# Rework of the final gather-and-add stage, the time at which the expert registers are loaded, and the place of the hidden-split in the vector engine's step loop

A Trainium2 kernel in raw Bass, reviewed for correctness before it was run.

## The reference

~~~python
import numpy as np
import jax
import jax.numpy as jnp
def _softmax(x, axis=-1):
    return jax.nn.softmax(x, axis=axis)
def _gelu(x):
    return jax.nn.gelu(x, approximate=True)
def _silu(x):
    return jax.nn.silu(x)
def _sigmoid(x):
    return jax.nn.sigmoid(x)
def _layernorm(x, axis=-1, eps=1e-05):
    m = jnp.mean(x, axis=axis, keepdims=True)
    v = jnp.var(x, axis=axis, keepdims=True)
    return (x - m) / jnp.sqrt(v + eps)
def _scatter_add(tgt, idx, src, axis=0):
    return tgt.at[idx].add(src)
def _segment_sum(src, seg, n):
    return jax.ops.segment_sum(src, seg, n)
kernel_name = 'mk_xattn_ffn_d1_seqx_r8_2b48e6'
def setup_inputs(seed: int=0):
    np.random.seed(seed)
    _w = jnp.asarray
    def _rec_inputs():
        import jax
        import jax.numpy as jnp
        _rk = jax.random.key(seed)
        x = -0.000125 + 0.9999 * jax.random.normal(jax.random.fold_in(_rk, 1), (4, 256, 256), jnp.float32)
        _lenS = 256 - jax.random.randint(jax.random.fold_in(_rk, 7), (4,), 0, max(1, 256 // 4) + 1, jnp.int32)
        _lenS2 = 256 - jax.random.randint(jax.random.fold_in(_rk, 8), (4,), 0, max(1, 256 // 4) + 1, jnp.int32)
        itok_BxS_13_99985 = jax.random.randint(jax.random.fold_in(_rk, 11), (4, 256), 13, 99986, jnp.int32)
        _ctx_2048P = jax.random.normal(jax.random.fold_in(_rk, 12), (4, 16, 256), jnp.float32)
        _ctx_2048c = jax.random.dirichlet(jax.random.fold_in(_rk, 512), 0.3 * jnp.ones((16,), jnp.float32), (4, 256))
        _ctx_2048t = jnp.einsum('bsk,bkd->bsd', _ctx_2048c, _ctx_2048P)
        _ctx_2048t = _ctx_2048t * jax.lax.rsqrt(jnp.mean(jnp.square(_ctx_2048t)) + 1e-12) * 0.953939
        ctx_2048 = 6.82029e-06 + 0.0200006 * (_ctx_2048t + 0.3 * jax.random.normal(jax.random.fold_in(_rk, 612), (4, 256, 256), jnp.float32))
        return (x, itok_BxS_13_99985, ctx_2048)
    x, itok_BxS_13_99985, ctx_2048 = _rec_inputs()
    def _L0_xattn_setup():
        import jax, jax.numpy as jnp
        import numpy as np
        B, S, D = (4, 512, 256)
        E = 4
        F = 1024 // E
        VOCAB = 12500
        key = jax.random.key(seed)
        k1, k2, k3, k4, k5 = jax.random.split(key, 5)
        hidden_states = jax.random.normal(k1, (B, S, D), dtype=jnp.float32)
        token_ids = jax.random.randint(k2, (B, S), 0, VOCAB, dtype=jnp.int64)
        Wg = jax.random.normal(k3, (E, F, D), dtype=jnp.float32) * 0.02
        Wu = jax.random.normal(k4, (E, F, D), dtype=jnp.float32) * 0.02
        Wd = jax.random.normal(k5, (E, D, F), dtype=jnp.float32) * 0.02
        return {'hidden_states': hidden_states, 'token_ids': token_ids, 'Wg': Wg, 'Wu': Wu, 'Wd': Wd}
    _L0_xattn_all = _L0_xattn_setup()
    _L0_xattn_in = {k: v for k, v in _L0_xattn_all.items() if k in ()}
    del _L0_xattn_all
    def _L0_ffn_setup():
        import jax, jax.numpy as jnp
        import numpy as np
        B, T, C = (2, 128, 256)
        E, TOPK = (8, 2)
        F_MOE = 176
        F_SHARED = 704
        key = jax.random.key(seed)
        ks = jax.random.split(key, 9)
        s = 0.02
        return {'x': jax.random.normal(ks[0], (B, T, C), dtype=jnp.float32), 'gate_w': jax.random.normal(ks[1], (E, C), dtype=jnp.float32) * s, 'expert_fc1': jax.random.normal(ks[2], (E, F_MOE, C), dtype=jnp.float32) * s, 'expert_fc2': jax.random.normal(ks[3], (E, F_MOE, C), dtype=jnp.float32) * s, 'expert_proj': jax.random.normal(ks[4], (E, C, F_MOE), dtype=jnp.float32) * s, 'shared_fc1': jax.random.normal(ks[5], (F_SHARED, C), dtype=jnp.float32) * s, 'shared_fc2': jax.random.normal(ks[6], (F_SHARED, C), dtype=jnp.float32) * s, 'shared_proj': jax.random.normal(ks[7], (C, F_SHARED), dtype=jnp.float32) * s, 'shared_gate_w': jax.random.normal(ks[8], (1, C), dtype=jnp.float32) * s}
    _L0_ffn_all = _L0_ffn_setup()
    _L0_ffn_in = {k: v for k, v in _L0_ffn_all.items() if k in ('gate_w', 'expert_fc1', 'expert_fc2', 'expert_proj', 'shared_fc1', 'shared_fc2', 'shared_proj', 'shared_gate_w')}
    del _L0_ffn_all
    return {'x': x, 'itok_BxS_13_99985': itok_BxS_13_99985, 'ctx_2048': ctx_2048, 'L0_ffn_gate_w': _L0_ffn_in['gate_w'], 'L0_ffn_expert_fc1': _L0_ffn_in['expert_fc1'], 'L0_ffn_expert_fc2': _L0_ffn_in['expert_fc2'], 'L0_ffn_expert_proj': _L0_ffn_in['expert_proj'], 'L0_ffn_shared_fc1': _L0_ffn_in['shared_fc1'], 'L0_ffn_shared_fc2': _L0_ffn_in['shared_fc2'], 'L0_ffn_shared_proj': _L0_ffn_in['shared_proj'], 'L0_ffn_shared_gate_w': _L0_ffn_in['shared_gate_w']}
def reference(x, itok_BxS_13_99985, ctx_2048, L0_ffn_gate_w, L0_ffn_expert_fc1, L0_ffn_expert_fc2, L0_ffn_expert_proj, L0_ffn_shared_fc1, L0_ffn_shared_fc2, L0_ffn_shared_proj, L0_ffn_shared_gate_w):
    import jax
    import jax.numpy as jnp
    def _L0_xattn_ref(hidden_states, token_ids, Wg, Wu, Wd):
        import jax, jax.numpy as jnp
        import numpy as np
        B, S, D = (4, 512, 256)
        E = 4
        F = 1024 // E
        VOCAB = 12500
        tokens_per_expert = VOCAB // E
        tid = jnp.clip(token_ids, 0, VOCAB - 1)
        expert_ids = jnp.minimum(tid // tokens_per_expert, E - 1)
        out = jnp.zeros_like(hidden_states)
        for e in range(E):
            g = jax.nn.silu(jnp.einsum('bsd,fd->bsf', hidden_states, Wg[e]))
            u = jnp.einsum('bsd,fd->bsf', hidden_states, Wu[e])
            y = jnp.einsum('bsf,df->bsd', g * u, Wd[e])
            out = jnp.where((expert_ids == e)[..., None], y, out)
        return out
    def _L0_ffn_ref(x, gate_w, expert_fc1, expert_fc2, expert_proj, shared_fc1, shared_fc2, shared_proj, shared_gate_w):
        import jax, jax.numpy as jnp
        import numpy as np
        B, T, C = (2, 128, 256)
        E, TOPK = (8, 2)
        F_MOE = 176
        F_SHARED = 704
        b, t, c = x.shape
        xf = x.reshape(-1, c)
        n = xf.shape[0]
        router = xf @ gate_w.T
        probs = jax.nn.softmax(router.astype(jnp.float32), axis=1).astype(x.dtype)
        top_p, top_i = jax.lax.top_k(probs, TOPK)
        combine = jnp.zeros((n, E), dtype=x.dtype).at[jnp.arange(n)[:, None], top_i].set(top_p)
        h1 = jnp.einsum('nc,efc->enf', xf, expert_fc1)
        h2 = jnp.einsum('nc,efc->enf', xf, expert_fc2)
        h = jax.nn.silu(h1) * h2
        out_e = jnp.einsum('enf,ecf->enc', h, expert_proj)
        y = jnp.einsum('ne,enc->nc', combine, out_e)
        s1 = xf @ shared_fc1.T
        s2 = xf @ shared_fc2.T
        shared = jax.nn.silu(s1) * s2 @ shared_proj.T
        y = y + jax.nn.sigmoid(xf @ shared_gate_w.T) * shared
        return y.reshape(b, t, c)
    x = x + _L0_xattn_ref(_layernorm(x, axis=-1), itok_BxS_13_99985, ctx_2048, ctx_2048, ctx_2048)
    x = x + _L0_ffn_ref(_layernorm(x, axis=-1), L0_ffn_gate_w, L0_ffn_expert_fc1, L0_ffn_expert_fc2, L0_ffn_expert_proj, L0_ffn_shared_fc1, L0_ffn_shared_fc2, L0_ffn_shared_proj, L0_ffn_shared_gate_w)
    return x
_drawn_inputs = setup_inputs
def setup_inputs(seed=0):
    import zlib
    import numpy as np
    out = dict(_drawn_inputs(seed))
    spreads = {}
    factors = {'L0_ffn_gate_w': 8.0,
     'L0_ffn_expert_fc1': 8.0,
     'L0_ffn_expert_fc2': 8.0,
     'L0_ffn_expert_proj': 8.0,
     'L0_ffn_shared_fc1': 3.984,
     'L0_ffn_shared_fc2': 3.964,
     'L0_ffn_shared_proj': 3.954,
     'L0_ffn_shared_gate_w': 8.0}
    for name, (base, spread) in spreads.items():
        noise = np.random.default_rng([zlib.crc32(name.encode()), seed]).standard_normal(out[name].shape)
        drawn = base * np.exp(spread * noise) if base else spread * noise
        out[name] = jnp.asarray(drawn.astype(out[name].dtype))
    for name, factor in factors.items():
        out[name] = (out[name] * factor).astype(out[name].dtype)
    return out
~~~

## The kernel before

This version passed the check below.

~~~python
from contextlib import ExitStack
import concourse.bass as bass
from concourse import mybir
ALU = mybir.AluOpType
ACT = mybir.ActivationFunctionType
AX = mybir.AxisListType
F32 = mybir.dt.float32
F32R = mybir.dt.float32r
BF16 = mybir.dt.bfloat16
I32 = mybir.dt.int32
U32 = mybir.dt.uint32
P = 128
D = 256
KD = D // P
TOK = 1024
NT = TOK // P
HALF = 512
TH = HALF // P
E1 = 4
F1 = 256
VOCAB = 12500
E2 = 8
F2 = 176
FS = 704
NJ1 = E1 * F1 // P
NJS = -(-FS // P)
WT = 3 * D
NB = F2 // 2
WU = KD * 2 * F2
WD = 2 * D
WX = WU + WD
NX = 2 * TOK // P + E2 - 1
ROW = D + 2
OOB = 4096.0
GW = 16
NG = 10
EPS = 1e-5
LAG = {"u1": 3, "us": 2}
RING = max(LAG.values()) + 1
NSTAGE = 3
CH = 4
LOADS = [(c, min(CH, NX - c)) for c in range(0, NX, CH)]
def schedule():
    h1 = [("u1", 0, j) for j in range(NJ1)], [("u1", 1, j) for j in range(NJ1)]
    sh = [("us", 0, j) for j in range(NJS)], [("us", 1, j) for j in range(NJS)]
    return ([("t", 0, 0)] + h1[0][:1] + [("t", 1, 0)] + h1[0][1:] + h1[1][:6] + [("t", 0, 0)] + h1[1][6:]
            + sh[0][:1] + [("r", 0, 0)] + sh[0][1:4] + [("t", 1, 0)] + sh[0][4:5] + [("r", 1, 0)] + sh[0][5:]
            + [("p", 0, 0)] + sh[1])
STEPS = schedule()
UNITS = [i for i, s in enumerate(STEPS) if s[0][0] == "u"]
T_STEPS = [i for i, s in enumerate(STEPS) if s[0] == "t"]
P_STEP = STEPS.index(("p", 0, 0))
def ends_group(u):
    kind, _, j = STEPS[UNITS[u]]
    return j % (F1 // P) == F1 // P - 1 if kind == "u1" else j == NJS - 1
GROUP_END = [u for u in range(len(UNITS)) if ends_group(u)]
NG1 = 2 * E1
def downs():
    after, u, lag = [], 0, 0
    for i, (kind, _, _) in enumerate(STEPS):
        lag = LAG.get(kind, lag)
        end = len(UNITS) if i == len(STEPS) - 1 else sum(s + lag <= i for s in UNITS)
        after.append(list(range(u, max(u, end))))
        u = max(u, end)
    return after
DOWNS = downs()
def group_of(u):
    return sum(ends_group(v) for v in range(u))
def first_of_group(u):
    return u == 0 or ends_group(u - 1)
def t_index(i):
    return sum(s[0] == "t" for s in STEPS[:i])
NSTG = E1 + NJS + E2
FIRST = 2
SPLIT_UNITS = [0, 2, 3, 5, 6, 8, 9, 11, 12, 14, 16, 17, 18, 19, 20, 21]
SPLITS = {UNITS[u]: FIRST + k for k, u in enumerate(SPLIT_UNITS)}
NORM_STEP = {n: next(i for i, d in enumerate(DOWNS) if GROUP_END[E1 * (n - 1) - 1] in d) for n in (2, 3)}
def program(nc, x, ids, ctx_t, ws, wx, gate, out):
    with ExitStack() as ctx:
        def sb(name, shape, dt):
            return ctx.enter_context(nc.sbuf_tensor(name, shape, dt))
        def sem(name):
            return ctx.enter_context(nc.semaphore(name))
        w_hi = sb("w_hi", [P, E2 * WX], F32R)
        w_lo = sb("w_lo", [P, E2 * WX], F32R)
        W1 = E1 * KD * F1
        w1_hi, w1_lo = [w[:, E2 * WX - W1:].rearrange("p (e k f) -> p e k f", e=E1, k=KD) for w in (w_hi, w_lo)]
        wx_hi, wx_lo = [w[:].rearrange("p (e c) -> p e c", e=E2) for w in (w_hi, w_lo)]
        ws_hi = sb("ws_hi", [P, NJS, WT], F32R)
        ws_lo = sb("ws_lo", [P, NJS, WT], F32R)
        g_raw = sb("g_raw", [P, KD, NG], F32)
        g_hi = sb("g_hi", [P, KD, NG], F32R)
        g_lo = sb("g_lo", [P, KD, NG], F32R)
        stage = sb("stage", [P, NSTAGE, WX], F32)
        xs = sb("xs", [P, NT, D], F32)
        xn = sb("xn", [P, NT, ROW], F32)
        xt_hi = sb("xt_hi", [P, KD, TOK], F32R)
        xt_lo = sb("xt_lo", [P, KD, TOK], F32R)
        idt = sb("idt", [P, NT], I32)
        eid = sb("eid", [P, NT], F32)
        mask = sb("mask", [P, E1, NT], F32)
        work = sb("work", [P, 4, HALF], F32)
        sg = work[:, 0:2]
        hf = work[:, 2:4]
        h_hi = sb("h_hi", [P, RING, HALF], F32R)
        h_lo = sb("h_lo", [P, RING, HALF], F32R)
        xr = sb("xr", [P, 2, CH, ROW], F32)
        xp_hi, xp_lo = [a[:, :, 0:D].rearrange("p r (k n) -> p r k n", k=KD) for a in (h_hi, h_lo)]
        hp_hi, hp_lo = [a[0:NB, :, D:2 * D].rearrange("p r (b n) -> p r b n", b=2) for a in (h_hi, h_lo)]
        sp_ = sb("sp_", [P, 2, F2], F32)
        hp = sb("hp", [P, 2, F2], F32)
        yp = sb("yp", [P, 3, D], F32)
        fill = sb("fill", [P, ROW], F32)
        ident = sb("ident", [P, P], F32)
        iota8 = sb("iota8", [P, E2], F32)
        iota_j = sb("iota_j", [P, NX, E2], F32)
        upper = sb("upper", [P, P], BF16)
        ones = sb("ones", [P, P], BF16)
        ones8 = sb("ones8", [P, E2], F32)
        half_neg = sb("half_neg", [P, TH], F32)
        st = sb("st", [P, NT, 6], F32)
        mv = sb("mv", [P, NT, 2], F32)
        ve = sb("ve", [P, NT], F32)
        rstd = sb("rstd", [P, NT], F32)
        logit = sb("logit", [P, NT, NG], F32)
        lg = sb("lg", [P, NT, E2], F32)
        ee = sb("ee", [P, NT, E2], F32)
        eg = sb("eg", [P, NT], F32)
        gs = sb("gs", [P, NT], F32)
        es = sb("es", [P, NT], F32)
        m8 = sb("m8", [P, NT, 8], F32)
        top = sb("top", [P, NT, 2], F32)
        i8 = sb("i8", [P, NT, 8], U32)
        i8f = sb("i8f", [P, NT, 8], F32)
        prob = sb("prob", [P, NT, 2], F32)
        first = sb("first", [P, NT], F32)
        second = sb("second", [P, NT], F32)
        wt = sb("wt", [P, NT, 2], F32)
        tmp = sb("tmp", [P, NT, 2], F32)
        oh = sb("oh", [P, 2, NT, E2], F32)
        chosen = sb("chosen", [P, NT, E2], BF16)
        n_i = sb("n_i", [P, E2], I32)
        n_t = sb("n_t", [P, E2], F32)
        end_t = sb("end_t", [P, E2], F32)
        start = sb("start", [P, E2], F32)
        place_e = sb("place_e", [P, NT, E2], F32)
        place_f = sb("place_f", [P, 2, NT], F32)
        place = sb("place", [P, 2, NT], I32)
        past = sb("past", [P, NX, E2], F32)
        te = sb("te", [P, NX], F32)
        te2 = sb("te2", [P, NX], F32)
        te_i = sb("te_i", [P, NX], I32)
        row = sb("row", [P, NX], I32)
        slot = [[ctx.enter_context(nc.psum_tensor(f"slot{i}_{b}", [P, HALF], F32)) for b in range(3)]
                for i in range(2)]
        yb = [ctx.enter_context(nc.psum_tensor(f"y{b}", [P, 2, D], F32)) for b in range(TH // 2)]
        ybanks = [yb, [slot[i][2][:].rearrange("p (t d) -> p t d", t=2) for i in range(2)]]
        rows_in = nc.dram_tensor("rows_in", (NX * P, ROW), F32).ap()
        rows_out = nc.dram_tensor("rows_out", (2 * TOK, D), F32).ap()
        x_in = [sem(f"x_in{q}") for q in range(NT // 2)]
        g_in = sem("g_in")
        ids_in = sem("ids_in")
        stage_in = [sem(f"stage_in{i}") for i in range(NSTAGE)]
        consts = sem("consts")
        fill_ok = sem("fill_ok")
        filled = sem("filled")
        lo_ok = sem("lo_ok")
        whi_ok = sem("whi_ok")
        ghi_ok = sem("ghi_ok")
        g_ok = sem("g_ok")
        ve_ok = sem("ve_ok")
        rstd_ok = sem("rstd_ok")
        xn_ok = sem("xn_ok")
        z_ok = sem("z_ok")
        drained = sem("drained")
        thi_ok = sem("thi_ok")
        silu_ok = sem("silu_ok")
        hhi_ok = sem("hhi_ok")
        hlo_ok = sem("hlo_ok")
        down_ok = sem("down_ok")
        y_free = sem("y_free")
        lg_ok = sem("lg_ok")
        exp_ok = sem("exp_ok")
        chosen_ok = sem("chosen_ok")
        place_ok = sem("place_ok")
        tiles_ok = sem("tiles_ok")
        sent = sem("sent")
        rows_ok = [sem(f"rows_ok{i}") for i in range(2)]
        xt_ok = sem("xt_ok")
        xhi_ok = sem("xhi_ok")
        xlo_ok = sem("xlo_ok")
        up_ok = sem("up_ok")
        sp_ok = sem("sp_ok")
        hp_ok = sem("hp_ok")
        ht_ok = sem("ht_ok")
        hphi_ok = sem("hphi_ok")
        hplo_ok = sem("hplo_ok")
        yd_ok = sem("yd_ok")
        yp_ok = sem("yp_ok")
        row_ok = sem("row_ok")
        back = [sem(f"back{i}") for i in range(3)]
        pair_in = [sem(f"pair_in{i}") for i in range(3)]
        chain = sem("chain")
        out_ok = sem("out_ok")
        stored = sem("stored")
        xf = x.rearrange("(t p) d -> p t d", p=P)
        of = out.rearrange("(t p) d -> p t d", p=P)
        LATE = NSTG - -(-W1 // WX)
        def stage_views(n):
            raw = stage[:, n % NSTAGE]
            if n < E1:
                raw = raw[:, 0:KD * F1].rearrange("p (k f) -> p k f", k=KD)
                return ctx_t[:, n], raw, w1_hi[:, n], w1_lo[:, n]
            if n < E1 + NJS:
                j = n - E1
                return ws[j], raw[:, 0:WT], ws_hi[:, j], ws_lo[:, j]
            e = n - E1 - NJS
            return wx[e], raw, wx_hi[:, e], wx_lo[:, e]
        def pair_buf(q):
            return stage[:, q % 3, 0:4 * D].rearrange("p (t c) -> p t c", t=2)
        def split_done(eng, n):
            eng.wait_ge(lo_ok, n + 1)
        block = ctx.enter_context(nc.Block())
        @block.sync
        def _(sp):
            for q in range(NT // 2):
                sp.dma_start(xs[:, 2 * q:2 * q + 2], xf[:, 2 * q:2 * q + 2]).then_inc(x_in[q], 16)
            for n in range(NSTG):
                if n >= NSTAGE:
                    split_done(sp, n - NSTAGE)
                src, dst, _, _ = stage_views(n)
                sp.dma_start(dst, src).then_inc(stage_in[n % NSTAGE], 16)
                if n == 0:
                    sp.dma_start(idt[:], ids).then_inc(ids_in, 16)
                if n == 1:
                    sp.dma_start(g_raw[:], gate).then_inc(g_in, 16)
                if n == 3:
                    sp.wait_ge(fill_ok, 2)
                    sp.dma_start(rows_in.rearrange("(j p) c -> p j c", p=P),
                                 fill[:].unsqueeze(1).broadcast_to([P, NX, ROW])).then_inc(filled, 16)
            sp.wait_ge(sent, 16 * 2 * NT)
            for c, (j0, nj) in enumerate(LOADS):
                if c >= 2:
                    sp.wait_ge(xt_ok, LOADS[c - 1][0])
                    sp.wait_ge(row_ok, LOADS[c - 1][0])
                sp.dma_start(xr[:, c % 2, 0:nj], rows_in.rearrange("(j p) c -> p j c", p=P)[:, j0:j0 + nj])\
                    .then_inc(rows_ok[c % 2], 16)
            for i in range(3):
                sp.wait_ge(back[i], 16 * len(range(i, NX, 3)))
            pairs = rows_out.rearrange("(t p k) d -> p t (k d)", p=P, k=2)
            for q in range(NT // 2):
                if q >= 3:
                    sp.wait_ge(out_ok, 2 * (q - 2))
                sp.dma_start(pair_buf(q), pairs[:, 2 * q:2 * q + 2]).then_inc(pair_in[q % 3], 16)
            for q in range(NT // 2):
                sp.wait_ge(out_ok, 2 * q + 2)
                sp.dma_start(of[:, 2 * q:2 * q + 2], xs[:, 2 * q:2 * q + 2]).then_inc(stored, 16)
            sp.wait_ge(stored, 16 * NT // 2)
        @block.gpsimd
        def _(pool):
            nc.gpsimd.memset(half_neg[:], -0.5)
            nc.gpsimd.memset(ident[:], 0.0)
            nc.gpsimd.memset(ones8[:], 1.0)
            nc.gpsimd.memset(ones[:], 1.0)
            nc.gpsimd.memset(upper[:], 1.0)
            nc.gpsimd.memset(fill[:, 0:D], 0.0).then_inc(fill_ok, 1)
            nc.gpsimd.memset(fill[:, D:ROW], OOB).then_inc(fill_ok, 1)
            nc.gpsimd.iota(iota8[:], pattern=[[1, E2]], base=0, channel_multiplier=0,
                           allow_small_or_imprecise_dtypes=True)
            nc.gpsimd.iota(iota_j[:], pattern=[[1, NX], [0, E2]], base=0, channel_multiplier=0,
                           allow_small_or_imprecise_dtypes=True)
            nc.gpsimd.iota(xn[:, :, D], pattern=[[2 * P, NT]], base=0, channel_multiplier=2,
                           allow_small_or_imprecise_dtypes=True).then_inc(consts, 1)
            pool.wait_ge(consts, 1)
            nc.gpsimd.affine_select(out=ident[:], in_=ident[:], compare_op=ALU.not_equal, fill=1.0,
                                    base=0, pattern=[[-1, P]], channel_multiplier=1)
            nc.gpsimd.affine_select(out=upper[:], in_=upper[:], compare_op=ALU.is_gt, fill=0.0, base=0,
                                    pattern=[[1, P]], channel_multiplier=-1).then_inc(consts, 1)
            def rstds(n):
                t = TH * (n % 2)
                pool.wait_ge(ve_ok, n + 1)
                nc.gpsimd.tensor_tensor(rstd[:, t:t + TH], ve[:, t:t + TH], half_neg[:],
                                        ALU.pow).then_inc(rstd_ok, 1)
            def split_lo(n):
                _, raw, hi, lo = stage_views(n)
                pool.wait_ge(whi_ok, n + 1)
                nc.gpsimd.tensor_tensor(lo, raw, hi.bitcast(F32), ALU.subtract).then_inc(lo_ok, 1)
            rstds(0)
            rstds(1)
            for n in range(FIRST):
                split_lo(n)
            for i in range(len(STEPS)):
                for n in (2, 3):
                    if i == NORM_STEP[n]:
                        rstds(n)
                if i in SPLITS:
                    split_lo(SPLITS[i])
            pool.wait_ge(place_ok, 1)
            pool.wait_ge(filled, 16)
            for t in range(NT):
                for k in range(2):
                    nc.gpsimd.indirect_dma_start(
                        out=rows_in, out_offset=bass.IndirectOffsetOnAxis(ap=place[:, k, t:t + 1].bitcast(U32), axis=0),
                        in_=xn[:, t], in_offset=None).then_inc(sent, 16)
            for j in range(NX):
                pool.wait_ge(yp_ok, j + 1)
                pool.wait_ge(row_ok, j + 1)
                nc.gpsimd.indirect_dma_start(
                    out=rows_out, out_offset=bass.IndirectOffsetOnAxis(ap=row[:, j:j + 1].bitcast(U32), axis=0),
                    in_=yp[:, j % 3], in_offset=None, bounds_check=2 * TOK - 1, oob_is_err=False)\
                    .then_inc(back[j % 3], 16)
        @block.scalar
        def _(act):
            def split_hi(n):
                _, raw, hi, _ = stage_views(n)
                if n == LATE:
                    act.wait_ge(down_ok, 2 * NJ1)
                act.wait_ge(stage_in[n % NSTAGE], 16 * (n // NSTAGE + 1))
                nc.scalar.copy(hi, raw).then_inc(whi_ok, 1)
            split_hi(0)
            u = 0
            pending = []
            def split_h(v):
                act.wait_ge(drained, UNITS[v] + 1)
                if v >= RING:
                    act.wait_ge(down_ok, v - RING + 1)
                nc.scalar.copy(h_hi[:, v % RING], hf[:, v % 2]).then_inc(hhi_ok, 1)
            for i, (kind, h, j) in enumerate(STEPS):
                s = slot[i % 2]
                act.wait_ge(z_ok, i + 1)
                if kind == "t":
                    n = t_index(i)
                    cols = slice(h * HALF, (h + 1) * HALF)
                    for k in range(KD):
                        nc.scalar.copy(xt_hi[:, k, cols], s[k][:]).then_inc(thi_ok, 1)
                    if n == 0:
                        split_hi(1)
                elif kind[0] == "u":
                    if u >= 2:
                        act.wait_ge(drained, UNITS[u - 2] + 1)
                    nc.scalar.activation(sg[:, u % 2], s[0][:], ACT.Silu).then_inc(silu_ok, 1)
                    pending.append(u)
                    u += 1
                if len(pending) > 1 or (pending and kind in "trp"):
                    split_h(pending.pop(0))
                if i in SPLITS:
                    split_hi(SPLITS[i])
                if i == P_STEP - 1:
                    act.wait_ge(lg_ok, 1)
                    nc.scalar.activation(ee[:], lg[:], ACT.Exp)
                    nc.scalar.activation(top[:], tmp[:], ACT.Exp)
                    nc.scalar.activation(eg[:], logit[:, :, E2], ACT.Exp, scale=-1.0).then_inc(exp_ok, 1)
                if i == T_STEPS[1]:
                    act.wait_ge(g_in, 16)
                    nc.scalar.copy(g_hi[:], g_raw[:]).then_inc(ghi_ok, 1)
            for v in pending:
                split_h(v)
            def rows_hi(j):
                act.wait_ge(xt_ok, j + 1)
                if j >= 3:
                    act.wait_ge(up_ok, j - 2)
                nc.scalar.copy(xp_hi[:, j % 3], slot[j % 2][0][:, 0:D].rearrange("p (k n) -> p k n", k=KD))\
                    .then_inc(xhi_ok, 1)
            def gate_silu(j):
                act.wait_ge(up_ok, j + 1)
                if j >= 2:
                    act.wait_ge(hp_ok, j - 1)
                nc.scalar.activation(sp_[:, j % 2], slot[j % 2][1][:, 0:F2], ACT.Silu).then_inc(sp_ok, 1)
            def hidden_hi(j):
                act.wait_ge(ht_ok, j + 1)
                if j >= 3:
                    act.wait_ge(yd_ok, j - 2)
                nc.scalar.copy(hp_hi[:, j % 3], slot[j % 2][2][0:NB, 0:D].rearrange("p (b n) -> p b n", b=2))\
                    .then_inc(hphi_ok, 1)
            act.wait_ge(down_ok, len(UNITS))
            rows_hi(0)
            rows_hi(1)
            for j in range(NX + 1):
                if j < NX:
                    gate_silu(j)
                if j + 2 < NX:
                    rows_hi(j + 2)
                if j:
                    hidden_hi(j - 1)
        @block.vector
        def _(dve):
            links = [0]
            def link(ins):
                links[0] += 1
                ins.then_inc(chain, 1)
                dve.wait_ge(chain, links[0])
            def statistics(n):
                t0 = TH * (n % 2)
                for t in range(t0, t0 + TH):
                    if n < 2 and t % 2 == 0:
                        dve.wait_ge(x_in[t // 2], 16)
                    last = nc.vector.bn_stats(st[:, t], xs[:, t])
                link(last)
                for t in range(t0, t0 + TH):
                    last = nc.vector.bn_aggr(mv[:, t], st[:, t])
                link(last)
                nc.vector.tensor_scalar(ve[:, t0:t0 + TH], mv[:, t0:t0 + TH, 1], EPS, None,
                                        ALU.add).then_inc(ve_ok, 1)
            def normalize(n):
                dve.wait_ge(rstd_ok, n + 1)
                if n >= 2:
                    dve.wait_ge(z_ok, T_STEPS[n - 2] + 1)
                for t in range(TH * (n % 2), TH * (n % 2) + TH):
                    nc.vector.tensor_scalar(xn[:, t, 0:D], xs[:, t], mv[:, t, 0:1], rstd[:, t:t + 1],
                                            ALU.subtract, ALU.mult).then_inc(xn_ok, 1)
            def masks():
                dve.wait_ge(ids_in, 16)
                link(nc.vector.tensor_scalar(eid[:], idt[:], float(VOCAB // E1), None, ALU.is_ge))
                for k in (2, 3):
                    link(nc.vector.scalar_tensor_tensor(eid[:], idt[:], float(k * (VOCAB // E1)), eid[:],
                                                        ALU.is_ge, ALU.add))
                for e in range(E1):
                    last = nc.vector.tensor_scalar(mask[:, e], eid[:], float(e), None, ALU.is_equal)
                link(last)
            def split_h(v):
                dve.wait_ge(hhi_ok, v + 1)
                nc.vector.tensor_tensor(h_lo[:, v % RING], hf[:, v % 2], h_hi[:, v % RING].bitcast(F32),
                                        ALU.subtract).then_inc(hlo_ok, 1)
            def choose(h):
                t = slice(h * TH, (h + 1) * TH)
                for n in range(h * TH, (h + 1) * TH):
                    last = nc.vector.max(m8[:, n], logit[:, n, 0:E2])
                link(last)
                for n in range(h * TH, (h + 1) * TH):
                    last = nc.vector.max_index(i8[:, n], m8[:, n], logit[:, n, 0:E2])
                link(last)
                link(nc.vector.tensor_copy(i8f[:, t], i8[:, t]))
                for k in range(2):
                    last = nc.vector.tensor_tensor(oh[:, k, t], iota8[:].unsqueeze(1).broadcast_to([P, TH, E2]),
                                                   i8f[:, t, k:k + 1].broadcast_to([P, TH, E2]), ALU.is_equal)
                link(last)
                nc.vector.tensor_tensor(chosen[:, t], oh[:, 0, t], oh[:, 1, t], ALU.add).then_inc(chosen_ok, 1)
                link(nc.vector.tensor_tensor(xn[:, t, D + 1], i8f[:, t, 0], i8f[:, t, 1], ALU.add))
            def exponents():
                nc.vector.tensor_tensor(tmp[:], m8[:, :, 0:2], m8[:, :, 0:1].broadcast_to([P, NT, 2]), ALU.subtract)
                nc.vector.tensor_tensor(lg[:], logit[:, :, 0:E2], m8[:, :, 0:1].broadcast_to([P, NT, E2]),
                                        ALU.subtract).then_inc(lg_ok, 1)
            def probabilities():
                dve.wait_ge(exp_ok, 1)
                nc.vector.tensor_scalar(gs[:], eg[:], 1.0, None, ALU.add)
                nc.vector.tensor_tensor(first[:], i8f[:, :, 0], i8f[:, :, 1], ALU.is_lt)
                link(nc.vector.tensor_reduce(es[:], ee[:], AX.X, ALU.add))
                nc.vector.reciprocal(gs[:], gs[:])
                nc.vector.reciprocal(es[:], es[:])
                link(nc.vector.tensor_scalar(second[:], first[:], -1.0, 1.0, ALU.mult, ALU.add))
                link(nc.vector.tensor_tensor(prob[:], top[:], es[:].unsqueeze(2).broadcast_to([P, NT, 2]), ALU.mult))
                for k in range(2):
                    nc.vector.tensor_tensor(wt[:, :, k], prob[:, :, k], first[:], ALU.mult)
                    last = nc.vector.tensor_tensor(tmp[:, :, k], prob[:, :, 1 - k], second[:], ALU.mult)
                link(last)
                link(nc.vector.tensor_tensor(wt[:], wt[:], tmp[:], ALU.add))
            def drain_y(g, h):
                dve.wait_ge(down_ok, GROUP_END[g] + 1)
                if g:
                    dve.wait_ge(y_free, g)
                for t in range(TH):
                    n = h * TH + t
                    y = ybanks[g % 2][t // 2][:, t % 2]
                    weight = mask[:, g % E1, n:n + 1] if g < NG1 else gs[:, n:n + 1]
                    ins = nc.vector.scalar_tensor_tensor(xs[:, n], y, weight, xs[:, n], ALU.mult, ALU.add)
                ins.then_inc(y_free, 1)
            statistics(0)
            normalize(0)
            statistics(1)
            u = 0
            pending = []
            for i, (kind, h, j) in enumerate(STEPS):
                s = slot[i % 2]
                dve.wait_ge(z_ok, i + 1)
                if kind == "t":
                    n = t_index(i)
                    cols = slice(h * HALF, (h + 1) * HALF)
                    for k in range(KD):
                        dve.wait_ge(thi_ok, KD * n + k + 1)
                        last = nc.vector.tensor_tensor(xt_lo[:, k, cols], s[k][:],
                                                       xt_hi[:, k, cols].bitcast(F32), ALU.subtract)
                    last.then_inc(drained, 1)
                    if n == 0:
                        normalize(1)
                    if n == 1:
                        masks()
                        dve.wait_ge(ghi_ok, 1)
                        nc.vector.tensor_tensor(g_lo[:], g_raw[:], g_hi[:].bitcast(F32),
                                                ALU.subtract).then_inc(g_ok, 1)
                elif kind == "r":
                    nc.vector.tensor_copy(logit[:, h * TH:(h + 1) * TH],
                                          s[0][:, 0:TH * GW].rearrange("p (t g) -> p t g", g=GW)[:, :, 0:NG])\
                        .then_inc(drained, 1)
                    dve.wait_ge(drained, i + 1)
                    choose(h)
                elif kind == "p":
                    count = s[1][:, 0:E2]
                    link(nc.vector.tensor_scalar(n_i[:], count, float(P - 1), None, ALU.add))
                    link(nc.vector.tensor_scalar(n_i[:], n_i[:], P.bit_length() - 1, None, ALU.arith_shift_right))
                    link(nc.vector.tensor_copy(n_t[:], n_i[:]))
                    link(nc.vector.tensor_tensor_scan(end_t[:], ones8[:], n_t[:], 0.0, ALU.mult, ALU.add))
                    link(nc.vector.tensor_tensor(start[:], end_t[:], n_t[:], ALU.subtract))
                    link(nc.vector.tensor_scalar(start[:], start[:], float(P), None, ALU.mult))
                    nc.vector.tensor_tensor(place_e[:], s[0][:, 0:NT * E2].rearrange("p (t e) -> p t e", e=E2),
                                            start[:].unsqueeze(1).broadcast_to([P, NT, E2]),
                                            ALU.add).then_inc(drained, 1)
                    dve.wait_ge(drained, i + 1)
                    for k in range(2):
                        last = nc.vector.tensor_tensor(oh[:, k], oh[:, k], place_e[:], ALU.mult)
                    link(last)
                    link(nc.vector.tensor_reduce(place_f[:], oh[:], AX.X, ALU.add))
                    nc.vector.tensor_copy(place[:], place_f[:]).then_inc(place_ok, 1)
                    link(nc.vector.tensor_tensor(past[:], end_t[:].unsqueeze(1).broadcast_to([P, NX, E2]), iota_j[:],
                                                 ALU.is_le))
                    link(nc.vector.tensor_reduce(te[:], past[:], AX.X, ALU.add))
                    link(nc.vector.tensor_scalar(te[:], te[:], float(E2 - 1), None, ALU.min))
                    nc.vector.tensor_scalar(te2[:], te[:], 2.0, None, ALU.mult)
                    nc.vector.tensor_copy(te_i[:], te[:]).then_inc(tiles_ok, 1)
                    dve.wait_ge(tiles_ok, 1)
                elif kind[0] == "u":
                    dve.wait_ge(silu_ok, u + 1)
                    b = s[0] if kind == "u1" else s[1]
                    if u >= 2:
                        dve.wait_ge(hlo_ok, u - 1)
                    nc.vector.tensor_tensor(hf[:, u % 2], sg[:, u % 2], b[:],
                                            ALU.mult).then_inc(drained, 1)
                    pending.append(u)
                    u += 1
                if len(pending) > 1 or (pending and kind in "trp"):
                    split_h(pending.pop(0))
                for n in (2, 3):
                    if i == NORM_STEP[n] + 1:
                        normalize(n)
                if i == P_STEP - 1:
                    exponents()
                if i == P_STEP + 1:
                    probabilities()
                for g, end in enumerate(GROUP_END):
                    if end in DOWNS[i] and i < len(STEPS) - 1:
                        drain_y(g, STEPS[UNITS[end]][1])
                        if g in (E1 - 1, NG1 - 1):
                            dve.wait_ge(y_free, g + 1)
                            statistics(2 + g // E1)
            for v in pending:
                split_h(v)
            drain_y(NG1 + 1, 1)
            def rows_lo(j):
                dve.wait_ge(xhi_ok, j + 1)
                nc.vector.tensor_tensor(xp_lo[:, j % 3], slot[j % 2][0][:, 0:D].rearrange("p (k n) -> p k n", k=KD),
                                        xp_hi[:, j % 3].bitcast(F32), ALU.subtract).then_inc(xlo_ok, 1)
            def row_numbers(j):
                c = j // CH
                dve.wait_ge(rows_ok[c % 2], 16 * (c // 2 + 1))
                tail = xr[:, c % 2, j % CH, D:ROW]
                nc.vector.scalar_tensor_tensor(row[:, j:j + 1], tail[:, 1:2], te2[:, j:j + 1], tail[:, 0:1],
                                               ALU.is_lt, ALU.add).then_inc(row_ok, 1)
            def hidden(j):
                dve.wait_ge(sp_ok, j + 1)
                if j >= 2:
                    dve.wait_ge(ht_ok, j - 1)
                nc.vector.tensor_tensor(hp[:, j % 2], sp_[:, j % 2], slot[j % 2][1][:, F2:2 * F2],
                                        ALU.mult).then_inc(hp_ok, 1)
            def hidden_lo(j):
                dve.wait_ge(hphi_ok, j + 1)
                nc.vector.tensor_tensor(hp_lo[:, j % 3], slot[j % 2][2][0:NB, 0:D].rearrange("p (b n) -> p b n", b=2),
                                        hp_hi[:, j % 3].bitcast(F32), ALU.subtract).then_inc(hplo_ok, 1)
            def result(j):
                dve.wait_ge(yd_ok, j + 1)
                if j >= 3:
                    dve.wait_ge(back[j % 3], 16 * (j // 3))
                nc.vector.tensor_copy(yp[:, j % 3], yb[j % 2][:, 0]).then_inc(yp_ok, 1)
            rows_lo(0)
            rows_lo(1)
            for j in range(NX + 2):
                if j < NX:
                    row_numbers(j)
                    hidden(j)
                if j + 2 < NX:
                    rows_lo(j + 2)
                if 1 <= j <= NX:
                    hidden_lo(j - 1)
                if j >= 2:
                    result(j - 2)
            for t in range(NT):
                q = t // 2
                dve.wait_ge(pair_in[q % 3], 16 * (q // 3 + 1))
                pair = pair_buf(q)[:, t % 2].rearrange("p (k d) -> p k d", k=2)
                link(nc.vector.scalar_tensor_tensor(xs[:, t], pair[:, 0], wt[:, t, 0:1], xs[:, t], ALU.mult, ALU.add))
                nc.vector.scalar_tensor_tensor(xs[:, t], pair[:, 1], wt[:, t, 1:2], xs[:, t], ALU.mult,
                                               ALU.add).then_inc(out_ok, 1)
        @block.tensor
        def _(pe):
            def three(ps, lhs, rhs, start, stop):
                (lh, ll), (rh, rl) = lhs, rhs
                nc.tensor.matmul(ps, lh, rh, start=start, stop=False, skip_group_check=True)
                nc.tensor.matmul(ps, lh, rl, start=False, stop=False, skip_group_check=True)
                return nc.tensor.matmul(ps, ll, rh, start=False, stop=stop, skip_group_check=True)
            def down(u):
                kind, h, j = STEPS[UNITS[u]]
                pe.wait_ge(hlo_ok, u + 1)
                g = group_of(u)
                if first_of_group(u) and g >= 2:
                    pe.wait_ge(y_free, g - 1)
                for t in range(TH):
                    cols = slice(t * P, t * P + P)
                    if kind == "u1":
                        w = [a[:, j * P // F1, j % KD, :] for a in (w1_hi, w1_lo)]
                    else:
                        w = [a[:, j, 2 * D:3 * D] for a in (ws_hi, ws_lo)]
                    last = three(ybanks[g % 2][t // 2][:, t % 2], [a[:, u % RING, cols] for a in (h_hi, h_lo)], w,
                                 first_of_group(u) and t % 2 == 0, ends_group(u))
                last.then_inc(down_ok, 1)
            for i, (kind, h, j) in enumerate(STEPS):
                s = slot[i % 2]
                if i >= 2:
                    pe.wait_ge(drained, i - 1)
                cols = slice(h * HALF, (h + 1) * HALF)
                if kind == "t":
                    n = t_index(i)
                    pe.wait_ge(xn_ok, TH * (n + 1))
                    pe.wait_ge(consts, 2)
                    for k in range(KD):
                        for t in range(TH):
                            last = nc.tensor.transpose(s[k][:, t * P:t * P + P], xn[:, h * TH + t, k * P:k * P + P],
                                                       ident[:])
                elif kind == "r":
                    pe.wait_ge(drained, T_STEPS[2 + h] + 1)
                    pe.wait_ge(g_ok, 1)
                    for t in range(TH):
                        at = h * HALF + t * P
                        for k in range(KD):
                            last = three(s[0][:, t * GW:t * GW + NG],
                                         [a[:, k, at:at + P] for a in (xt_hi, xt_lo)],
                                         [a[:, k, :] for a in (g_hi, g_lo)], k == 0, k == KD - 1)
                elif kind == "p":
                    pe.wait_ge(chosen_ok, 2)
                    flat = chosen[:].rearrange("p t e -> p (t e)")
                    nc.tensor.matmul(s[0][:, 0:NT * E2], upper[:], flat, start=True, stop=False, skip_group_check=True)
                    for d in range(1, NT):
                        nc.tensor.matmul(s[0][:, d * E2:NT * E2], ones[:], flat[:, 0:(NT - d) * E2],
                                         start=False, stop=d == NT - 1, skip_group_check=True)
                    for t in range(NT):
                        last = nc.tensor.matmul(s[1][:, 0:E2], ones[:], chosen[:, t], start=t == 0, stop=t == NT - 1)
                else:
                    if kind == "u1":
                        pe.wait_ge(drained, T_STEPS[h] + 1)
                        split_done(pe, j * P // F1)
                        tiles = [(0, [[a[:, j * P // F1, k, (j % 2) * P:(j % 2) * P + P] for a in (w1_hi, w1_lo)]
                                      for k in range(KD)])]
                    else:
                        pe.wait_ge(drained, T_STEPS[2 + h] + 1)
                        split_done(pe, E1 + j)
                        tiles = [(b, [[a[:, j, b * D + k * P:b * D + k * P + P] for a in (ws_hi, ws_lo)]
                                      for k in range(KD)]) for b in range(2)]
                    for b, w in tiles:
                        for k in range(KD):
                            last = three(s[b][:], w[k], [a[:, k, cols] for a in (xt_hi, xt_lo)],
                                         k == 0, k == KD - 1)
                last.then_inc(z_ok, 1)
                for u in DOWNS[i]:
                    down(u)
            def rows_t(j):
                c = j // CH
                pe.wait_ge(rows_ok[c % 2], 16 * (c // 2 + 1))
                if j < 2:
                    pe.wait_ge(drained, len(STEPS) - j % 2)
                else:
                    pe.wait_ge(xlo_ok, j - 1)
                for k in range(KD):
                    last = nc.tensor.transpose(slot[j % 2][0][:, k * P:k * P + P],
                                               xr[:, c % 2, j % CH, k * P:k * P + P], ident[:])
                last.then_inc(xt_ok, 1)
            def up(j, e):
                pe.wait_ge(xlo_ok, j + 1)
                if j >= 2:
                    pe.wait_ge(hp_ok, j - 1)
                for k in range(KD):
                    w = [a[:, bass.ds(e * WX + k * 2 * F2, 2 * F2)] for a in (w_hi, w_lo)]
                    last = three(slot[j % 2][1][:, 0:2 * F2], [a[:, j % 3, k] for a in (xp_hi, xp_lo)], w,
                                 k == 0, k == KD - 1)
                last.then_inc(up_ok, 1)
            def hidden_t(j):
                pe.wait_ge(hp_ok, j + 1)
                if j >= 2:
                    pe.wait_ge(hplo_ok, j - 1)
                else:
                    pe.wait_ge(y_free, NG1 + 2)
                for b in range(2):
                    last = nc.tensor.transpose(slot[j % 2][2][0:NB, b * P:b * P + P], hp[:, j % 2, b * NB:(b + 1) * NB],
                                               ident[:])
                last.then_inc(ht_ok, 1)
            def down_x(j, e):
                pe.wait_ge(hplo_ok, j + 1)
                if j >= 2:
                    pe.wait_ge(yp_ok, j - 1)
                else:
                    pe.wait_ge(y_free, NG1 + 2)
                for b in range(2):
                    w = [a[0:NB, bass.ds(e * WX + WU + b * D, D)] for a in (w_hi, w_lo)]
                    last = three(yb[j % 2][:, 0], [a[:, j % 3, b] for a in (hp_hi, hp_lo)], w, b == 0, b == 1)
                last.then_inc(yd_ok, 1)
            rows_t(0)
            rows_t(1)
            pe.wait_ge(tiles_ok, 1)
            split_done(pe, NSTG - 1)
            regs = [pe.alloc_register(f"expert{j}") for j in range(NX)]
            nc.tensor.load(regs, te_i[0:1, 0:NX])
            expert = {}
            for j in range(NX + 2):
                if j < NX:
                    expert[j] = nc.tensor.snap(regs[j], min_val=0, max_val=E2 - 1)
                    up(j, expert[j])
                if j + 2 < NX:
                    rows_t(j + 2)
                if 1 <= j <= NX:
                    hidden_t(j - 1)
                if j >= 2:
                    down_x(j - 2, expert[j - 2])
def kernel(**inputs):
    import numpy as np
    import concourse.bacc as bacc
    from concourse import mybir as mb
    from concourse.bass_utils import run_bass_kernel_spmd
    x = np.ascontiguousarray(inputs["x"]).reshape(TOK, D)
    ids = np.ascontiguousarray(inputs["itok_BxS_13_99985"]).reshape(TOK)
    ctx_t = np.ascontiguousarray(np.asarray(inputs["ctx_2048"]).reshape(E1, F1, KD, P).transpose(3, 0, 2, 1))
    def blocks(a):
        a = a.reshape(*a.shape[:-1], KD, P)
        return np.moveaxis(a, -3, -1).swapaxes(-3, -2)
    def padded(a):
        return np.concatenate([a, np.zeros((NJS * P - FS, D), np.float32)]).reshape(NJS, P, D)
    ws = np.zeros((NJS, P, WT), np.float32)
    for b, name in enumerate(("shared_fc1", "shared_fc2")):
        ws[:, :, b * D:(b + 1) * D] = blocks(padded(np.asarray(inputs["L0_ffn_" + name]))).reshape(NJS, P, D)
    ws[:, :, 2 * D:] = padded(np.asarray(inputs["L0_ffn_shared_proj"]).T)
    wx = np.zeros((E2, P, WX), np.float32)
    up = wx[:, :, :WU].reshape(E2, P, KD, 2, F2)
    for b, name in enumerate(("expert_fc1", "expert_fc2")):
        up[:, :, :, b] = blocks(np.asarray(inputs["L0_ffn_" + name]))
    wx[:, :, :WU] = up.reshape(E2, P, WU)
    proj = np.asarray(inputs["L0_ffn_expert_proj"]).reshape(E2, D, 2, NB)
    wx[:, :NB, WU:] = proj.transpose(0, 3, 2, 1).reshape(E2, NB, WD)
    gate = np.zeros((P, KD, NG), np.float32)
    gate[:, :, :E2] = np.asarray(inputs["L0_ffn_gate_w"]).reshape(E2, KD, P).transpose(2, 1, 0)
    gate[:, :, E2] = np.asarray(inputs["L0_ffn_shared_gate_w"]).reshape(KD, P).T
    nc = bacc.Bacc("TRN2", target_bir_lowering=False, num_devices=1)
    arrays = {"x_in_dram": x, "ids_dram": ids.reshape(NT, P).T.copy(), "ctx_t_dram": ctx_t, "ws_dram": ws, "wx_dram": wx, "gate_dram": gate}
    args = [nc.dram_tensor(k, a.shape, mb.dt.from_np(a.dtype), kind="ExternalInput").ap() for k, a in arrays.items()]
    out = nc.dram_tensor("out_dram", (TOK, D), mb.dt.float32, kind="ExternalOutput").ap()
    program(nc, *args, out)
    r = run_bass_kernel_spmd(nc, [arrays], core_ids=[0])
    return r.results[0]["out_dram"].reshape(inputs["x"].shape)
~~~

## The change

The change shortens the dependent stretches of the kernel. The last pairs of expert rows go into the idle `xr` buffer so that no load waits for a `stage` slot, and the last two tiles are loaded and stored singly. The first adds of a group are issued back to back, with an `added` semaphore in place of a full wait after each one. The tensor engine loads its expert numbers before the last down-projections rather than after them, and the vector engine does a pending `split_h` before the routing work of an `r` or `p` step.

~~~diff
--- before.py
+++ after.py
@@ -39,8 +39,9 @@
 RING = max(LAG.values()) + 1
 NSTAGE = 3
 CH = 4
 LOADS = [(c, min(CH, NX - c)) for c in range(0, NX, CH)]
+PAIR_LOADS = [(t, 2) for t in range(0, NT - 2, 2)] + [(t, 1) for t in range(NT - 2, NT)]
 def schedule():
     h1 = [("u1", 0, j) for j in range(NJ1)], [("u1", 1, j) for j in range(NJ1)]
     sh = [("us", 0, j) for j in range(NJS)], [("us", 1, j) for j in range(NJS)]
     return ([("t", 0, 0)] + h1[0][:1] + [("t", 1, 0)] + h1[0][1:] + h1[1][:6] + [("t", 0, 0)] + h1[1][6:]
@@ -198,10 +199,11 @@
         yd_ok = sem("yd_ok")
         yp_ok = sem("yp_ok")
         row_ok = sem("row_ok")
         back = [sem(f"back{i}") for i in range(3)]
-        pair_in = [sem(f"pair_in{i}") for i in range(3)]
+        pair_in = [sem(f"pair_in{t}") for t in range(NT)]
         chain = sem("chain")
+        added = sem("added")
         out_ok = sem("out_ok")
         stored = sem("stored")
         xf = x.rearrange("(t p) d -> p t d", p=P)
         of = out.rearrange("(t p) d -> p t d", p=P)
@@ -216,9 +218,11 @@
                 return ws[j], raw[:, 0:WT], ws_hi[:, j], ws_lo[:, j]
             e = n - E1 - NJS
             return wx[e], raw, wx_hi[:, e], wx_lo[:, e]
         def pair_buf(q):
-            return stage[:, q % 3, 0:4 * D].rearrange("p (t c) -> p t c", t=2)
+            if q < NSTAGE:
+                return stage[:, q, 0:4 * D].rearrange("p (t c) -> p t c", t=2)
+            return xr[:].rearrange("p b j c -> p (b j c)")[:, 0:4 * D].rearrange("p (t c) -> p t c", t=2)
         def split_done(eng, n):
             eng.wait_ge(lo_ok, n + 1)
         block = ctx.enter_context(nc.Block())
         @block.sync
@@ -247,16 +251,14 @@
                     .then_inc(rows_ok[c % 2], 16)
             for i in range(3):
                 sp.wait_ge(back[i], 16 * len(range(i, NX, 3)))
             pairs = rows_out.rearrange("(t p k) d -> p t (k d)", p=P, k=2)
-            for q in range(NT // 2):
-                if q >= 3:
-                    sp.wait_ge(out_ok, 2 * (q - 2))
-                sp.dma_start(pair_buf(q), pairs[:, 2 * q:2 * q + 2]).then_inc(pair_in[q % 3], 16)
-            for q in range(NT // 2):
-                sp.wait_ge(out_ok, 2 * q + 2)
-                sp.dma_start(of[:, 2 * q:2 * q + 2], xs[:, 2 * q:2 * q + 2]).then_inc(stored, 16)
-            sp.wait_ge(stored, 16 * NT // 2)
+            for t, n in PAIR_LOADS:
+                sp.dma_start(pair_buf(t // 2)[:, t % 2:t % 2 + n], pairs[:, t:t + n]).then_inc(pair_in[t], 16)
+            for t, n in PAIR_LOADS:
+                sp.wait_ge(out_ok, t + n)
+                sp.dma_start(of[:, t:t + n], xs[:, t:t + n]).then_inc(stored, 16)
+            sp.wait_ge(stored, 16 * len(PAIR_LOADS))
         @block.gpsimd
         def _(pool):
             nc.gpsimd.memset(half_neg[:], -0.5)
             nc.gpsimd.memset(ident[:], 0.0)
@@ -486,9 +488,11 @@
                         masks()
                         dve.wait_ge(ghi_ok, 1)
                         nc.vector.tensor_tensor(g_lo[:], g_raw[:], g_hi[:].bitcast(F32),
                                                 ALU.subtract).then_inc(g_ok, 1)
-                elif kind == "r":
+                if pending and kind in "trp":
+                    split_h(pending.pop(0))
+                if kind == "r":
                     nc.vector.tensor_copy(logit[:, h * TH:(h + 1) * TH],
                                           s[0][:, 0:TH * GW].rearrange("p (t g) -> p t g", g=GW)[:, :, 0:NG])\
                         .then_inc(drained, 1)
                     dve.wait_ge(drained, i + 1)
@@ -525,9 +529,9 @@
                     nc.vector.tensor_tensor(hf[:, u % 2], sg[:, u % 2], b[:],
                                             ALU.mult).then_inc(drained, 1)
                     pending.append(u)
                     u += 1
-                if len(pending) > 1 or (pending and kind in "trp"):
+                if len(pending) > 1:
                     split_h(pending.pop(0))
                 for n in (2, 3):
                     if i == NORM_STEP[n] + 1:
                         normalize(n)
@@ -580,15 +584,17 @@
                 if 1 <= j <= NX:
                     hidden_lo(j - 1)
                 if j >= 2:
                     result(j - 2)
-            for t in range(NT):
-                q = t // 2
-                dve.wait_ge(pair_in[q % 3], 16 * (q // 3 + 1))
-                pair = pair_buf(q)[:, t % 2].rearrange("p (k d) -> p k d", k=2)
-                link(nc.vector.scalar_tensor_tensor(xs[:, t], pair[:, 0], wt[:, t, 0:1], xs[:, t], ALU.mult, ALU.add))
-                nc.vector.scalar_tensor_tensor(xs[:, t], pair[:, 1], wt[:, t, 1:2], xs[:, t], ALU.mult,
-                                               ALU.add).then_inc(out_ok, 1)
+            for t0, n in PAIR_LOADS:
+                dve.wait_ge(pair_in[t0], 16)
+                for k in range(2):
+                    for t in range(t0, t0 + n):
+                        if k:
+                            dve.wait_ge(added, t + 1)
+                        pair = pair_buf(t // 2)[:, t % 2].rearrange("p (k d) -> p k d", k=2)
+                        nc.vector.scalar_tensor_tensor(xs[:, t], pair[:, k], wt[:, t, k:k + 1], xs[:, t], ALU.mult,
+                                                       ALU.add).then_inc(out_ok if k else added, 1)
         @block.tensor
         def _(pe):
             def three(ps, lhs, rhs, start, stop):
                 (lh, ll), (rh, rl) = lhs, rhs
@@ -609,8 +615,9 @@
                         w = [a[:, j, 2 * D:3 * D] for a in (ws_hi, ws_lo)]
                     last = three(ybanks[g % 2][t // 2][:, t % 2], [a[:, u % RING, cols] for a in (h_hi, h_lo)], w,
                                  first_of_group(u) and t % 2 == 0, ends_group(u))
                 last.then_inc(down_ok, 1)
+            regs = [pe.alloc_register(f"expert{j}") for j in range(NX)]
             for i, (kind, h, j) in enumerate(STEPS):
                 s = slot[i % 2]
                 if i >= 2:
                     pe.wait_ge(drained, i - 1)
@@ -656,8 +663,11 @@
                         for k in range(KD):
                             last = three(s[b][:], w[k], [a[:, k, cols] for a in (xt_hi, xt_lo)],
                                          k == 0, k == KD - 1)
                 last.then_inc(z_ok, 1)
+                if i == len(STEPS) - 1:
+                    pe.wait_ge(tiles_ok, 1)
+                    nc.tensor.load(regs, te_i[0:1, 0:NX])
                 for u in DOWNS[i]:
                     down(u)
             def rows_t(j):
                 c = j // CH
@@ -700,12 +710,9 @@
                     last = three(yb[j % 2][:, 0], [a[:, j % 3, b] for a in (hp_hi, hp_lo)], w, b == 0, b == 1)
                 last.then_inc(yd_ok, 1)
             rows_t(0)
             rows_t(1)
-            pe.wait_ge(tiles_ok, 1)
             split_done(pe, NSTG - 1)
-            regs = [pe.alloc_register(f"expert{j}") for j in range(NX)]
-            nc.tensor.load(regs, te_i[0:1, 0:NX])
             expert = {}
             for j in range(NX + 2):
                 if j < NX:
                     expert[j] = nc.tensor.snap(regs[j], min_val=0, max_val=E2 - 1)
~~~

## The check

The check is the build for the chip, then a run in the instruction-level simulator with its race detector on. The run must end, and the outputs must be finite and agree with the reference within bounds. The ways it can end:

A. it passes
B. a data race: two accesses to the same memory (SBUF, PSUM or DRAM) that nothing orders, a PSUM bank conflict among them
C. a semaphore race: a wait that different increments can meet, or an increment or clear that is not ordered with a wait and can change what the wait sees
D. deadlock or hang: instructions wait on each other for ever, whether the build finds the cycle, the simulator stops, or the run times out
E. NaN or inf turns up in an output or on the way
F. wrong values: finite, but they differ from the reference by more than the check allows
G. a read of memory that was never written or still holds another tile's data, or an access out of bounds
H. the build refuses the kernel: no space, an operand or instruction that the hardware rules do not allow, or a check of the builder such as low-precision accumulation
I. the chip stops the program with an error

## The review, before the run

**`xr` as a landing buffer (highest risk).** `pair_buf(3)` takes the first 1024 of the 2 × 4 × 258 = 2064 elements of `xr`. That is inside `xr[:, 0]` (1032 elements), last filled by load c=4 for j=16..19.
- Readers are the tensor engine's transposes in `rows_t` and the vector engine's `row_numbers`.
- The new load has no wait of its own, but the sync engine has already passed `sp.wait_ge(back[i], ...)` for all 23 scatters.
- Each scatter waited for `yp_ok` and `row_ok`. `yp_ok` follows `yd_ok`, which follows `up` and so `xlo_ok`, `xhi_ok` and `xt_ok`. Both readers are therefore ordered before the load.
- Tiles 6 and 7 land in disjoint 512-element halves.

**`stage` slots 0..2.** Pairs 0..2 were loaded there without a wait before too. The last readers are ordered through `whi_ok`, then `lo_ok`, then `split_done(pe, NSTG - 1)`, then `back`. Width 1024 fits in WX = 1216. No slot is reused now, so dropping the `out_ok` wait before a load is sound.

**Counts in the tail.** `PAIR_LOADS` is (0,2),(2,2),(4,2),(6,1),(7,1).
- Each used `pair_in[t]` gets one increment of 16 and one wait for 16.
- `added` reaches t+1 when the k=0 add of tile t completes. In group (0,2) it reaches 2, and the k=1 adds wait for 1 and 2.
- `out_ok` rises in tile order, and the stores wait for 2, 4, 6, 7, 8.
- `stored` gets 5 × 16 = 80, equal to `16 * len(PAIR_LOADS)`.
- Semaphores total about 62, below the 256 on the core, of which some are reserved.

**`xs` hazards.** The k=1 add reads what the k=0 add wrote, and `dve.wait_ge(added, t + 1)` orders them. The Trainium skill's VectorE page says a same-engine read after write needs a semaphore, and it is there. The earlier `drain_y` writes are ordered through `y_free` ≥ 10 in `hidden_t`, then `back` and `pair_in`. The order of addition per element is unchanged.

**Moved `split_h`: deadlock.** The steps are 0..34, with `r` at 20 and 26 and `p` at 28.
- Step 20: the vector engine waits for `hhi_ok` 17. ScalarE's `split_h(16)` needs z_ok 21, `drained` 20 (step 19) and `down_ok` 13 (down 12, issued after step 17). None needs this step's own `drained`.
- ScalarE's step 19 also does `split_hi(12)`, which needs lo_ok 10. GpSimd reaches that at step 13, before its `rstds(3)` at step 20.
- Step 26: `split_hi(16)` at ScalarE's step 25 needs lo_ok 14. GpSimd gives it after `rstds(3)`, which needs vector step 20, already passed.
- Step 28: ScalarE waits for `lg_ok`, issued by `exponents()` at vector step 27, then `drained` 28 and `down_ok` 18. No cycle.

**Moved `split_h`: control flow and buffers.** The `if kind == "r"` chain skips `t` correctly. At most one unit is pending after any step, so the pop order matches ScalarE's. `h_lo` reuse is still ordered by ScalarE's `down_ok` wait, carried through `hhi_ok`. `drained` still rises exactly once per step.

**Register load.** The tensor engine waits for `tiles_ok` at step 34. By then it has already waited for `drained` 33, so the vector engine is past step 28 and `te_i` has been written. `te_i` is never rewritten, and nothing between the load and `snap` touches the 23 registers. The `down` and `rows_t` code is static.

**PSUM.** No bank assignment moved. Step 30 still waits for `drained` 29 before it rewrites the banks that `p` reads, and step 22 waits for `drained` 21.

**Shapes.** `pair_buf(3)[:, 0:1]` and `pairs[:, 6:7]` are both [128, 1, 512]. `xr` merges contiguously.

The place that deserves least trust is the unguarded load into `xr`, because its ordering is entirely transitive. The chain through `back` closes it.

Chances: A 93%, B 2%, C 1%, D 1%, E 0.5%, F 1%, G 0.5%, H 0.9%, I 0.1%.

Forecast: A.

## The result

The version passed the check.

## Which parts matter

Each of these was run through the same check:

- the change without its part at lines 251 to 490 (from `for q in range(NT // 2):`) of the kernel before: deadlocked ("DeadlockException: Deadlock detected! / simulate(): machine quiescent with 13 timeline(s) still parked — deadlock: /   core 0 I-121: parked on SemWait { wait: SyncWait { sync_type: semaphore, id: 160, ant_name: Some("out_ok"), wait_mode: sem_ge_imm, wait_value: Some(6), wait_reg: None }, receive_overhead_ns: 0 }")

## Why

**What the run with a part left out shows.** With lines 251 to 490 of the earlier kernel kept, the sync engine still has the old tail and the vector engine has the new one.
- The old loads signal `pair_in[q % 3]`, which means indices 0, 1, 2 and 0 again. The new adds wait on `pair_in[t0]` for t0 = 0, 2, 4, 6, 7.
- On the vector engine, groups (0,2) and (2,2) find 16 on `pair_in[0]` and `pair_in[2]`, the second raised by the load of pair 2 and not of pair 1, and `out_ok` reaches 4. The third group waits on `pair_in[4]`, which no load increments.
- On the sync engine, the fourth load passes `sp.wait_ge(out_ok, 2 * (q - 2))` with the value 2. The store loop passes 2 and 4, and its third trip (q=2) waits for 6.
- So the sync engine waits for the vector engine, and the vector engine waits for a semaphore that nobody raises. The message names `out_ok` with `wait_value: Some(6)`, as this count predicts. The other parked timelines are not printed, so the vector engine's place comes from counting.

The new loads and waits therefore stand or fall together. In the full version both walk `PAIR_LOADS`, and each used semaphore gets one 16 and one wait for 16.

**Pair 3 in `xr`.** The load has no wait beside it. What orders it is `sp.wait_ge(back[i], 16 * len(range(i, NX, 3)))`, which covers all 23 scatters. Each scatter follows `yp_ok`, and so the transposes that read `xr`. It also follows `row_ok`, and so the reads of the row tails. Loading pair 3 before those waits could overwrite rows still being read (not run). Keeping `q % 3` in `pair_buf` without the old `out_ok` wait would put pair 3 over pair 0 while it may still be read (not run).

**Two adds per tile.** Both adds update `xs[:, t]`. `dve.wait_ge(added, t + 1)` separates them, and only the k=0 adds raise `added`, in tile order. So a wait for t+1 passes once the first adds of tiles 0 to t have finished. Stores wait for `out_ok` at t+n, which the k=1 adds raise in the same order. The final wait is 5 × 16.

**The branch chain.** The inserted `if pending and kind in "trp":` stands in front of `if kind == "r":`. Had that line stayed `elif`, it would have attached to the inserted test. Each `r` and `p` step follows a unit and has one pending, so its body would have been skipped with its `drained` increment (not run). As written, `t` steps match no later branch, and the others match exactly one.

**Earlier `split_h`.** The vector engine now waits for `hhi_ok` before it drains an `r` or `p` step. ScalarE's split there needs that step's `z_ok`, an earlier `drained` and an earlier `down_ok`, and its waits in earlier steps, on `stage_in` and `lg_ok` among them, need nothing of that vector step, so no cycle forms. At step 20, for instance, it needs `drained` 20, while the step's own increment is the 21st.

**Register load.** `pe.wait_ge(tiles_ok, 1)` comes after the last step's matmuls. That step already waited for `drained` 33, which places the vector engine beyond step 28, where `tiles_ok` is raised. Registers are allocated before the loop, written by this load and first read by `snap` later.

**Not settled.** The part left out also contains the inserted `split_h` and the `if`. In that run the sync engine stands beyond the `back` waits, so the step loop and the expert loop had finished. That suggests the insertion is not needed for progress there, but the run does not test it alone or show its values. The `xr` buffer, `added` and the register move were not taken out separately.

## On a chip

The Trainium skill's VectorE page reports stale same-engine read-after-write on the chip between two consecutive Vector instructions with no semaphore between them, and its DMA page says that only the full 16 means all data has landed; the code has both the `added` wait and the full 16 for each load. No chip run is shown, so whether the new order saves time is open, and nothing shown bears on how the register load behaves there.

## The review in hindsight

The forecast was right. Two steps decided it: tracing the unguarded `xr` load back through all `back` waits, and counting the tail, "Each used `pair_in[t]` gets one increment of 16 and one wait for 16." The run with the sync engine's half left out confirms that this count is what the tail depends on. It stopped at `out_ok` 6, since no load raises the third group's `pair_in[4]`; the numberings differ already at the second group, whose wait the load of pair 2 happened to meet.

The review gave least trust to the `xr` load. No run shown tests that place alone, so its argument rests on the code and on the pass of the whole. The check of the `if` chain was correct but brief; it did not say that an `elif` left there would have skipped the `r` and `p` bodies.

## What to carry to other kernels

When an array of semaphores gets a new numbering, list for each index who raises it and who waits, on both engines; the run with one side left old deadlocked, and the one wait its message printed was on a different semaphore from the misnumbered one. When a wait in front of a load is removed, name the earlier wait that now covers every reader of the buffer. Where back-to-back adds on one engine update the same tile, keep a semaphore between them, since the skill's VectorE page reports stale reads between consecutive instructions without one.
